# GRU recurrence kernel: output projection re-laid as 64 rows by 256 columns with split-K partials, its bias seeding and residual add rescheduled, x-projection pieces redistributed, and the carried z*h product handed across loop trips

A Trainium2 kernel in raw Bass, reviewed for correctness before it was run.

## The reference

~~~python
import numpy as np
import jax
import jax.numpy as jnp
def _softmax(x, axis=-1):
    return jax.nn.softmax(x, axis=axis)
def _gelu(x):
    return jax.nn.gelu(x, approximate=True)
def _silu(x):
    return jax.nn.silu(x)
def _sigmoid(x):
    return jax.nn.sigmoid(x)
def _layernorm(x, axis=-1, eps=1e-05):
    m = jnp.mean(x, axis=axis, keepdims=True)
    v = jnp.var(x, axis=axis, keepdims=True)
    return (x - m) / jnp.sqrt(v + eps)
def _scatter_add(tgt, idx, src, axis=0):
    return tgt.at[idx].add(src)
def _segment_sum(src, seg, n):
    return jax.ops.segment_sum(src, seg, n)
kernel_name = 'mk_cond_resid_d1_seqx_r4_8652c8'
def setup_inputs(seed: int=0):
    np.random.seed(seed)
    _w = jnp.asarray
    def _rec_inputs():
        import jax
        import jax.numpy as jnp
        _rk = jax.random.key(seed)
        x = 0.0001044 + 1 * jax.random.normal(jax.random.fold_in(_rk, 1), (32, 256, 256), jnp.float32)
        _lenS = 256 - jax.random.randint(jax.random.fold_in(_rk, 7), (32,), 0, max(1, 256 // 4) + 1, jnp.int32)
        _lenS2 = 256 - jax.random.randint(jax.random.fold_in(_rk, 8), (32,), 0, max(1, 256 // 4) + 1, jnp.int32)
        cond_1024 = 0.00141218 + 0.997886 * jax.random.normal(jax.random.fold_in(_rk, 11), (32, 256), jnp.float32)
        return (x, cond_1024)
    x, cond_1024 = _rec_inputs()
    def _L0_cond_setup():
        import jax, jax.numpy as jnp
        import numpy as np
        B, T, C = (64, 128, 256)
        key = jax.random.key(seed)
        ks = jax.random.split(key, 17)
        s_in = 1.0 / np.sqrt(C)
        def lin(kw, kb, fan_in):
            s = 1.0 / np.sqrt(fan_in)
            W = jax.random.uniform(kw, (C, fan_in), jnp.float32, -s, s)
            b = jax.random.uniform(kb, (C,), jnp.float32, -s, s)
            return (W, b)
        Wxz, bxz = lin(ks[0], ks[1], C)
        Whz, bhz = lin(ks[2], ks[3], C)
        Wxr, bxr = lin(ks[4], ks[5], C)
        Whr, bhr = lin(ks[6], ks[7], C)
        Wxh, bxh = lin(ks[8], ks[9], C)
        Whh, bhh = lin(ks[10], ks[11], C)
        Whq, bhq = lin(ks[12], ks[13], C)
        X = jax.random.normal(ks[14], (B, T, C), jnp.float32)
        h0 = jax.random.normal(ks[15], (B, C), jnp.float32)
        return {'X': X, 'h0': h0, 'Wxz': Wxz, 'bxz': bxz, 'Whz': Whz, 'bhz': bhz, 'Wxr': Wxr, 'bxr': bxr, 'Whr': Whr, 'bhr': bhr, 'Wxh': Wxh, 'bxh': bxh, 'Whh': Whh, 'bhh': bhh, 'Whq': Whq, 'bhq': bhq}
    _L0_cond_all = _L0_cond_setup()
    _L0_cond_in = {k: v for k, v in _L0_cond_all.items() if k in ('Wxz', 'bxz', 'Whz', 'bhz', 'Wxr', 'bxr', 'Whr', 'bhr', 'Wxh', 'bxh', 'Whh', 'bhh', 'Whq', 'bhq')}
    del _L0_cond_all
    return {'x': x, 'cond_1024': cond_1024, 'L0_cond_Wxz': _L0_cond_in['Wxz'], 'L0_cond_bxz': _L0_cond_in['bxz'], 'L0_cond_Whz': _L0_cond_in['Whz'], 'L0_cond_bhz': _L0_cond_in['bhz'], 'L0_cond_Wxr': _L0_cond_in['Wxr'], 'L0_cond_bxr': _L0_cond_in['bxr'], 'L0_cond_Whr': _L0_cond_in['Whr'], 'L0_cond_bhr': _L0_cond_in['bhr'], 'L0_cond_Wxh': _L0_cond_in['Wxh'], 'L0_cond_bxh': _L0_cond_in['bxh'], 'L0_cond_Whh': _L0_cond_in['Whh'], 'L0_cond_bhh': _L0_cond_in['bhh'], 'L0_cond_Whq': _L0_cond_in['Whq'], 'L0_cond_bhq': _L0_cond_in['bhq']}
def reference(x, cond_1024, L0_cond_Wxz, L0_cond_bxz, L0_cond_Whz, L0_cond_bhz, L0_cond_Wxr, L0_cond_bxr, L0_cond_Whr, L0_cond_bhr, L0_cond_Wxh, L0_cond_bxh, L0_cond_Whh, L0_cond_bhh, L0_cond_Whq, L0_cond_bhq):
    import jax
    import jax.numpy as jnp
    def _L0_cond_ref(X, h0, Wxz, bxz, Whz, bhz, Wxr, bxr, Whr, bhr, Wxh, bxh, Whh, bhh, Whq, bhq):
        import jax, jax.numpy as jnp
        import numpy as np
        B, T, C = (64, 128, 256)
        Xz = jnp.einsum('btc,hc->tbh', X, Wxz) + bxz
        Xr = jnp.einsum('btc,hc->tbh', X, Wxr) + bxr
        Xh = jnp.einsum('btc,hc->tbh', X, Wxh) + bxh
        def step(H, xs):
            xz, xr, xh = xs
            Z = jax.nn.sigmoid(xz + H @ Whz.T + bhz)
            R = jax.nn.sigmoid(xr + H @ Whr.T + bhr)
            H_tilda = jnp.tanh(xh + R * H @ Whh.T + bhh)
            H_new = Z * H + (1.0 - Z) * H_tilda
            Y = H_new @ Whq.T + bhq
            return (H_new, Y)
        _, Ys = jax.lax.scan(step, h0, (Xz, Xr, Xh))
        return jnp.transpose(Ys, (1, 0, 2))
    x = x + _L0_cond_ref(x, cond_1024, L0_cond_Wxz, L0_cond_bxz, L0_cond_Whz, L0_cond_bhz, L0_cond_Wxr, L0_cond_bxr, L0_cond_Whr, L0_cond_bhr, L0_cond_Wxh, L0_cond_bxh, L0_cond_Whh, L0_cond_bhh, L0_cond_Whq, L0_cond_bhq)
    return x
_drawn_inputs = setup_inputs
def setup_inputs(seed=0):
    import zlib
    import numpy as np
    out = dict(_drawn_inputs(seed))
    spreads = {}
    factors = {'L0_cond_bxz': 21.65,
     'L0_cond_Whz': 3.845,
     'L0_cond_bhz': 23.279,
     'L0_cond_Wxr': 8.0,
     'L0_cond_bxr': 64.0,
     'L0_cond_Whr': 40.972,
     'L0_cond_bhr': 64.0,
     'L0_cond_bxh': 3.155,
     'L0_cond_bhh': 3.53}
    for name, (base, spread) in spreads.items():
        noise = np.random.default_rng([zlib.crc32(name.encode()), seed]).standard_normal(out[name].shape)
        drawn = base * np.exp(spread * noise) if base else spread * noise
        out[name] = jnp.asarray(drawn.astype(out[name].dtype))
    for name, factor in factors.items():
        out[name] = (out[name] * factor).astype(out[name].dtype)
    return out
~~~

## The kernel before

This version passed the check below.

~~~python
import concourse.bass as bass
from concourse import mybir
from contextlib import ExitStack
B = 32
T = 256
C = 256
P = 128
K = C // P
NQ = P // B
CS = 2
NC = T // CS
W = CS * B
SLOTS = 2 * CS
NIT = NC // 2
PAD = 2
DMA = 16
R, N, Z = range(3)
ROUNDS = 24
WCOLS = 192
AHEAD = [((1, 0),)] + [((0, 0), (1, 0), (1, 1))] * (SLOTS - 1)
def gru_kernel(nc, xt, xr, h0t, wx, whz, whr, whh, whq, bxh, bq, out):
    fp32 = mybir.dt.float32
    bf16 = mybir.dt.bfloat16
    ALU = mybir.AluOpType
    ACT = mybir.ActivationFunctionType
    ctx = ExitStack()
    with ctx:
        def sb(name, shape, dt=fp32):
            return ctx.enter_context(nc.sbuf_tensor(name, shape, dt))
        def banks(name, n):
            return ctx.enter_context(nc.psum_tensor(name, [P, n, 512], fp32))
        def sem(name):
            return ctx.enter_context(nc.semaphore(name))
        wx_sb = sb("wx_sb", [P, 3, K, C])
        whz_sb = sb("whz_sb", [P, K, C])
        whr_sb = sb("whr_sb", [P, K, C])
        whh_sb = sb("whh_sb", [P, K, C])
        whq_sb = sb("whq_sb", [P, K, C])
        bxh_sb = sb("bxh_sb", [P, 2, K, 3])
        b_sb = sb("b_sb", [P, K, 3])
        bq_sb = sb("bq_sb", [P, P])
        ones_sb = sb("ones_sb", [P, WCOLS], bf16)
        act_warm = sb("act_warm", [1, 1])
        res_seen = sb("res_seen", [1, 1])
        xt_sb = sb("xt_sb", [P, 2, K, W])
        xres_sb = sb("xres_sb", [P, 2, P])
        o_sb = sb("o_sb", [P, 2, P])
        h_sb = sb("h_sb", [P, K, SLOTS, B])
        rh_sb = sb("rh_sb", [P, K, B])
        z_sb = sb("z_sb", [P, K, B])
        zh_sb = sb("zh_sb", [P, K, B])
        u_sb = sb("u_sb", [P, K, B])
        r_ps = banks("r_ps", K)
        c_ps = banks("c_ps", K)
        z_ps = [banks(f"z_ps{p}", 1) for p in range(2)]
        y_ps = [banks(f"y_ps{p}", 1) for p in range(2)]
        spare = slice(P, P + B)
        r_out = [[y_ps[1 - p][:, 0, spare], y_ps[p][:, 0, spare]] for p in range(2)]
        c_out = [[c_ps[:, 0, spare], z_ps[p][:, 0, spare]] for p in range(2)]
        s_wx = [sem(f"s_wx{gate}") for gate in (R, N, Z)]
        s_whz = sem("s_whz")
        s_whr = sem("s_whr")
        s_whh = sem("s_whh")
        s_whq = sem("s_whq")
        s_b = sem("s_b")
        s_bq = sem("s_bq")
        s_init = sem("s_init")
        s_xt = [sem(f"s_xt{p}") for p in range(2)]
        s_rows = [sem(f"s_rows{p}") for p in range(2)]
        s_ones = sem("s_ones")
        s_warm = sem("s_warm")
        s_bias = sem("s_bias")
        s_seed0 = sem("s_seed0")
        s_seed_r = sem("s_seed_r")
        s_seed_c = sem("s_seed_c")
        s_seed_z = sem("s_seed_z")
        s_seed_y = sem("s_seed_y")
        s_xt_used = sem("s_xt_used")
        s_r_ps = [sem(f"s_r_ps{o}") for o in range(K)]
        s_z_ps = sem("s_z_ps")
        s_c_ps = [sem(f"s_c_ps{o}") for o in range(K)]
        s_y_ps = sem("s_y_ps")
        s_r = [sem(f"s_r{o}") for o in range(K)]
        s_z = sem("s_z")
        s_c = [sem(f"s_c{o}") for o in range(K)]
        s_rh = [sem(f"s_rh{k}") for k in range(K)]
        s_u = [sem(f"s_u{k}") for k in range(K)]
        s_h = [sem(f"s_h{k}") for k in range(K)]
        s_zh = sem("s_zh")
        s_res = sem("s_res")
        block = ctx.enter_context(nc.Block())
        @block.sync
        def _(sp):
            sp.dma_start(xt_sb[:, 0], xt[PAD]).then_inc(s_xt[0], DMA)
            for gate in (R, N, Z):
                sp.dma_start(wx_sb[:, gate], wx[gate]).then_inc(s_wx[gate], DMA)
            sp.dma_start(xt_sb[:, 1], xt[PAD + 1]).then_inc(s_xt[1], DMA)
            sp.dma_start(bq_sb[:], bq).then_inc(s_bq, DMA)
            sp.dma_start(whq_sb[:], whq).then_inc(s_whq, DMA)
            for p in range(2):
                sp.dma_start(xres_sb[:, p], xr[p]).then_inc(s_rows[p], DMA)
            with sp.Fori(0, NIT) as i:
                for p in range(2):
                    c = i * 2 + p
                    sp.wait_ge(s_xt_used, c + 1)
                    sp.dma_start(xt_sb[:, p], xt[c + 2 + PAD]).then_inc(s_xt[p], DMA)
                    sp.wait_ge(s_res, c * CS + 2 * CS)
                    sp.dma_start(out[c], o_sb[:, p]).then_inc(s_rows[p], DMA)
                    sp.dma_start(xres_sb[:, p], xr[c + PAD]).then_inc(s_rows[p], DMA)
            for p in range(2):
                sp.wait_ge(s_res, (NC + p + 2) * CS)
                sp.dma_start(out[NC + p], o_sb[:, p]).then_inc(s_rows[p], DMA)
            for p in range(2):
                sp.wait_ge(s_xt[p], DMA * (NIT + 1))
                sp.wait_ge(s_rows[p], DMA * 2 * (NIT + 1))
        @block.scalar
        def _(act):
            act.dma_start(bxh_sb[:], bxh).then_inc(s_b, DMA)
            act.dma_start(h_sb[:, :, SLOTS - 1], h0t).then_inc(s_init, DMA)
            act.dma_start(whr_sb[:], whr).then_inc(s_whr, DMA)
            act.dma_start(whz_sb[:], whz).then_inc(s_whz, DMA)
            act.dma_start(whh_sb[:], whh).then_inc(s_whh, DMA)
            act.wait_ge(s_ones, 1)
            nc.scalar.activation(act_warm[:], ones_sb[0:1, 0:1], ACT.Sigmoid)
            def seed(ps, gate):
                return nc.scalar.copy(ps, b_sb[:, :, gate:gate + 1].to_broadcast([P, K, W]))
            def z_view(p):
                return z_ps[p][:, 0, 0:K * W].rearrange("p (o c) -> p o c", o=K)
            def seed_y(p):
                return nc.scalar.copy(y_ps[p][:, 0, 0:P], bq_sb[:])
            act.wait_ge(s_bias, 1)
            act.wait_ge(s_warm, 1)
            seed(r_ps[:, :, 0:W], R).then_inc(s_seed0, 1)
            seed(c_ps[:, :, 0:W], N).then_inc(s_seed0, 1)
            seed(c_ps[:, :, W:2 * W], N).then_inc(s_seed_c, CS)
            seed(z_view(0), Z).then_inc(s_seed0, 1)
            seed(z_view(1), Z).then_inc(s_seed_z, CS)
            act.wait_ge(s_warm, 2)
            act.wait_ge(s_bq, DMA)
            act.wait_ge(s_whq, DMA)
            seed_y(1).then_inc(s_seed_y, CS)
            with act.Fori(0, NIT) as i:
                for u in range(SLOTS):
                    t = i * SLOTS + u
                    p, s = divmod(u, CS)
                    here = slice(B * u, B * u + B)
                    for o in range(K):
                        act.wait_ge(s_r_ps[o], t + 1)
                        nc.scalar.activation(r_out[p][o], r_ps[:, o, here], ACT.Sigmoid).then_inc(s_r[o], 1)
                    if s == 0:
                        seed(r_ps[:, :, W * (1 - p):W * (1 - p) + W], R).then_inc(s_seed_r, CS)
                    act.wait_ge(s_z_ps, t + 1)
                    nc.scalar.activation(z_sb[:], z_view(p)[:, :, B * s:B * s + B], ACT.Sigmoid).then_inc(s_z, 1)
                    if s == CS - 1:
                        act.wait_ge(s_rh[1], t + 1)
                        seed_y(p).then_inc(s_seed_y, CS)
                    for o in range(K):
                        act.wait_ge(s_c_ps[o], t + 1)
                        nc.scalar.activation(c_out[p][o], c_ps[:, o, here], ACT.Tanh).then_inc(s_c[o], 1)
                    if s == CS - 1:
                        act.wait_ge(s_xt[p], (i + 2) * DMA)
                        act.wait_ge(s_c[1], t + 1)
                        act.wait_ge(s_u[0], t + 2)
                        seed(c_ps[:, :, W * p:W * p + W], N).then_inc(s_seed_c, CS)
                        act.wait_ge(s_u[1], t + 2)
                        seed(z_view(p), Z).then_inc(s_seed_z, CS)
        @block.vector
        def _(dve):
            nc.vector.memset(ones_sb[:], 1.0).then_inc(s_ones, 1)
            dve.wait_ge(s_b, DMA)
            nc.vector.tensor_tensor(b_sb[:], bxh_sb[:, 0], bxh_sb[:, 1], ALU.add).then_inc(s_bias, 1)
            dve.wait_ge(s_init, DMA)
            for k in range(K):
                nc.vector.memset(u_sb[:, k], 0.0).then_inc(s_u[k], 1)
                nc.vector.memset(h_sb[:, k, CS], 0.0).then_inc(s_h[k], 1)
            nc.vector.memset(res_seen[:], 0.0).then_inc(s_res, CS)
            def residual(p, chunk, row_dmas):
                dve.wait_ge(s_rows[p], row_dmas)
                dve.wait_ge(s_y_ps, chunk + PAD + 1)
                nc.vector.tensor_tensor(o_sb[:, p], y_ps[p][:, 0, 0:P], xres_sb[:, p], ALU.add).then_inc(s_res, CS)
            with dve.Fori(0, NIT) as i:
                for u in range(SLOTS):
                    t = i * SLOTS + u
                    p, s = divmod(u, CS)
                    old = h_sb[:, :, (u - 1) % SLOTS]
                    new = h_sb[:, :, u]
                    for k in range(K):
                        dve.wait_ge(s_r[k], t + 1)
                        if u > 0:
                            dve.wait_ge(s_h[k], t + 1)
                        nc.vector.tensor_tensor(rh_sb[:, k], r_out[p][k], old[:, k], ALU.mult).then_inc(s_rh[k], 1)
                    if s == 0:
                        residual(p, i * 2 + p - PAD, i * (2 * DMA) + DMA)
                    dve.wait_ge(s_z, t + 1)
                    nc.vector.tensor_tensor(zh_sb[:], z_sb[:], old, ALU.mult).then_inc(s_zh, 1)
                    for k in range(K):
                        dve.wait_ge(s_c[k], t + 1)
                        nc.vector.scalar_tensor_tensor(u_sb[:, k], z_sb[:, k], 1.0, c_out[p][k],
                                                       ALU.subtract, ALU.mult, reverse0=True).then_inc(s_u[k], 1)
                    dve.wait_ge(s_zh, t + 1)
                    for k in range(K):
                        dve.wait_ge(s_u[k], t + 2)
                        nc.vector.tensor_tensor(new[:, k], zh_sb[:, k], u_sb[:, k], ALU.add).then_inc(s_h[k], 1)
            for p in range(2):
                residual(p, NC + p - PAD, NIT * (2 * DMA) + DMA)
        @block.tensor
        def _(pe):
            def mm(ps, weights, moving, start=False, **kw):
                return nc.tensor.matmul(ps, weights, moving, start=start, stop=False, skip_group_check=True, **kw)
            def columns(ps, cols, w, k, o, moving, start=False):
                for j in range(NQ):
                    last = mm(ps[B * j:B * j + B, cols], w[:, k, P * o + B * j:P * o + B * j + B], moving,
                              start=start, tile_position=(0, B * j))
                return last
            def x_piece(p, gate, piece):
                o, k = divmod(piece, K)
                if gate == Z:
                    ps, cols = z_ps[p][:, 0], slice(W * o, W * o + W)
                else:
                    ps, cols = (r_ps if gate == R else c_ps)[:, o], slice(W * p, W * p + W)
                return columns(ps, cols, wx_sb[:, gate], k, o, xt_sb[:, p, k])
            def y_piece(p, k):
                for j in range(NQ):
                    half, step = divmod(j, CS)
                    last = mm(y_ps[p][B * j:B * j + B, 0, 0:P], h_sb[:, k, CS * p + step], whq_sb[:, k, P * half:P * half + P],
                              tile_position=(0, B * j))
                return last
            def r_part(u, k, o, moving):
                return columns(r_ps[:, o], slice(B * u, B * u + B), whr_sb, k, o, moving)
            warm_banks = [ps[:, o] for ps in (r_ps, c_ps) for o in range(K)]
            warm_banks += [ps[p][:, 0] for ps in (z_ps, y_ps) for p in range(2)]
            pe.wait_ge(s_ones, 1)
            for ps in warm_banks:
                warm = mm(ps[:, 0:P], ones_sb[:, 0:P], ones_sb[:, 0:P], start=True)
            warm.then_inc(s_warm, 1)
            other = y_ps[1][:, 0, 2 * P:2 * P + WCOLS]
            for n in range(ROUNDS):
                for j in range(NQ):
                    warm = mm(other[B * j:B * j + B], ones_sb[:, B * j:B * j + B], ones_sb[:], start=True,
                              tile_position=(0, B * j))
                if n == ROUNDS - 2:
                    warm.then_inc(s_y_ps, 1)
            warm.then_inc(s_warm, 1)
            pe.wait_ge(s_xt[0], DMA)
            for gate in (R, N, Z):
                pe.wait_ge(s_seed0, gate + 1)
                if gate == N:
                    pe.wait_ge(s_seed_c, CS)
                pe.wait_ge(s_wx[gate], DMA)
                for o in range(K):
                    for k in range(K):
                        ps = z_ps[0][:, 0, W * o:W * o + W] if gate == Z else (r_ps if gate == R else c_ps)[:, o, 0:W]
                        last = mm(ps, wx_sb[:, gate, k, P * o:P * o + P], xt_sb[:, 0, k])
            last.then_inc(s_xt_used, 1)
            pe.wait_ge(s_whr, DMA)
            pe.wait_ge(s_init, DMA)
            for k, o in AHEAD[0]:
                r_part(0, k, o, h_sb[:, k, SLOTS - 1])
            pe.wait_ge(s_whz, DMA)
            pe.wait_ge(s_whh, DMA)
            pe.wait_ge(s_xt[1], DMA)
            with pe.Fori(1, T + 1, SLOTS) as first:
                for u in range(SLOTS):
                    done = first + u if u else first
                    p, s = divmod(u, CS)
                    q = 1 - p
                    old = h_sb[:, :, (u - 1) % SLOTS]
                    pieces = (2 * s, 2 * s + 1)
                    if u == 0:
                        pe.wait_ge(s_u[1], done)
                        r_part(u, 1, 0, u_sb[:, 1])
                        pe.wait_ge(s_h[0], done)
                        r_part(u, 0, 0, old[:, 0]).then_inc(s_r_ps[0], 1)
                        r_part(u, 0, 1, old[:, 0])
                        pe.wait_ge(s_h[1], done)
                        r_part(u, 1, 1, old[:, 1]).then_inc(s_r_ps[1], 1)
                    else:
                        pe.wait_ge(s_u[0], done)
                        r_part(u, 0, 0, u_sb[:, 0])
                        pe.wait_ge(s_u[1], done)
                        r_part(u, 1, 0, u_sb[:, 1]).then_inc(s_r_ps[0], 1)
                        r_part(u, 1, 1, u_sb[:, 1])
                        pe.wait_ge(s_h[0], done)
                        r_part(u, 0, 1, old[:, 0]).then_inc(s_r_ps[1], 1)
                    if s == 0:
                        pe.wait_ge(s_seed_c, done)
                    x_piece(q, N, pieces[0])
                    if u > 0:
                        pe.wait_ge(s_h[1], done)
                    for o in range(K):
                        for k in range(K):
                            z_mm = columns(z_ps[p][:, 0], slice(W * o + B * s, W * o + B * s + B), whz_sb, k, o, old[:, k])
                    z_mm.then_inc(s_z_ps, 1)
                    x_piece(q, N, pieces[1])
                    if s == 0:
                        pe.wait_ge(s_seed_z, done)
                    x_piece(q, Z, pieces[0])
                    for k in range(K):
                        pe.wait_ge(s_rh[k], done)
                        for o in range(K):
                            c_mm = columns(c_ps[:, o], slice(B * u, B * u + B), whh_sb, k, o, rh_sb[:, k])
                            if k == K - 1:
                                c_mm.then_inc(s_c_ps[o], 1)
                    x_piece(q, Z, pieces[1])
                    if s == 0:
                        pe.wait_ge(s_seed_r, done)
                    for piece in pieces:
                        x_mm = x_piece(q, R, piece)
                    if s == CS - 1:
                        x_mm.then_inc(s_xt_used, 1)
                    pe.wait_ge(s_zh, done)
                    for k, o in AHEAD[(u + 1) % SLOTS]:
                        r_part((u + 1) % SLOTS, k, o, zh_sb[:, k])
                    if s == 0:
                        pe.wait_ge(s_seed_y, done)
                    y_mm = y_piece(q, s)
                    if s == CS - 1:
                        y_mm.then_inc(s_y_ps, 1)
            pe.wait_ge(s_seed_y, T + 1)
            for k in range(K):
                pe.wait_ge(s_h[k], T + 1)
            for k in range(K):
                y_mm = y_piece(1, k)
            y_mm.then_inc(s_y_ps, 1)
def kernel(x, cond_1024, L0_cond_Wxz, L0_cond_bxz, L0_cond_Whz, L0_cond_bhz, L0_cond_Wxr, L0_cond_bxr,
           L0_cond_Whr, L0_cond_bhr, L0_cond_Wxh, L0_cond_bxh, L0_cond_Whh, L0_cond_bhh, L0_cond_Whq,
           L0_cond_bhq):
    import numpy as np
    import concourse.bacc as bacc
    from concourse.bass_utils import run_bass_kernel_spmd
    def contraction_first(w):
        return np.asarray(w).T.reshape(K, P, C).transpose(1, 0, 2)
    x = np.asarray(x)
    def gate_biases(*b):
        return np.stack([np.asarray(v) for v in b]).reshape(3, K, P).transpose(2, 1, 0)
    chunks = x.transpose(2, 1, 0).reshape(K, P, NC, W).transpose(2, 1, 0, 3)
    rows = x.reshape(B, NC, CS, K, P).transpose(1, 3, 2, 0, 4).reshape(NC, P, P)
    arrays = {
        "xt": np.pad(chunks, ((PAD, PAD), (0, 0), (0, 0), (0, 0))),
        "xr": np.pad(rows, ((PAD, 0), (0, 0), (0, 0))),
        "h0t": np.asarray(cond_1024).T.reshape(K, P, B).transpose(1, 0, 2),
        "wx": np.stack([contraction_first(w) for w in (L0_cond_Wxr, L0_cond_Wxh, L0_cond_Wxz)]),
        "whz": contraction_first(L0_cond_Whz),
        "whr": contraction_first(L0_cond_Whr),
        "whh": contraction_first(L0_cond_Whh),
        "whq": contraction_first(L0_cond_Whq),
        "bxh": np.stack([gate_biases(L0_cond_bxr, L0_cond_bxh, L0_cond_bxz),
                         gate_biases(L0_cond_bhr, L0_cond_bhh, L0_cond_bhz)], axis=1),
        "bq": np.repeat(np.asarray(L0_cond_bhq).reshape(K, P), CS * B, axis=0),
    }
    nc = bacc.Bacc("TRN2", target_bir_lowering=False, num_devices=1)
    args, feed = [], {}
    for name, a in arrays.items():
        a = np.ascontiguousarray(a)
        feed[f"in_{name}_dram"] = a
        args.append(nc.dram_tensor(f"in_{name}_dram", a.shape, mybir.dt.from_np(a.dtype),
                                   kind="ExternalInput").ap())
    args.append(nc.dram_tensor("out_dram", (NC + PAD, P, P), mybir.dt.float32, kind="ExternalOutput").ap())
    gru_kernel(nc, *args)
    r = run_bass_kernel_spmd(nc, [feed], core_ids=[0])
    rows = r.results[0]["out_dram"][PAD:]
    return rows.reshape(NC, K, CS, B, P).transpose(3, 0, 2, 1, 4).reshape(B, T, C)
~~~

## The change

The output projection now runs once per two-step chunk as four column-tiled matmuls with a 256-wide moving operand. The two contraction halves land on partitions 0–63 and 64–127, and the vector engine adds them to the residual in two halves on consecutive steps. Every step, including the first of a loop trip, now builds the reset gate from `zh` plus `u`; `s_zh_pass` hands `zh` over the back edge. The x-projection pieces are spread by the tables `AT_R`, `AT_Z` and `AT_N` so that the tensor engine works during the waits of the recurrence.

~~~diff
--- before.py
+++ after.py
@@ -16,9 +16,13 @@
 DMA = 16
 R, N, Z = range(3)
 ROUNDS = 24
 WCOLS = 192
-AHEAD = [((1, 0),)] + [((0, 0), (1, 0), (1, 1))] * (SLOTS - 1)
+ROWS = CS * B
+AHEAD = ((0, 0), (1, 0), (1, 1))
+AT_R = ((N, 0),), ((N, 2),)
+AT_Z = ((N, 1), (Z, 0)), ((N, 3), (Z, 3))
+AT_N = ((Z, 1), (Z, 2), (R, 0), (R, 1), (R, 2)), ((R, 3),)
 def gru_kernel(nc, xt, xr, h0t, wx, whz, whr, whh, whq, bxh, bq, out):
     fp32 = mybir.dt.float32
     bf16 = mybir.dt.bfloat16
     ALU = mybir.AluOpType
@@ -37,15 +41,15 @@
         whh_sb = sb("whh_sb", [P, K, C])
         whq_sb = sb("whq_sb", [P, K, C])
         bxh_sb = sb("bxh_sb", [P, 2, K, 3])
         b_sb = sb("b_sb", [P, K, 3])
-        bq_sb = sb("bq_sb", [P, P])
-        ones_sb = sb("ones_sb", [P, WCOLS], bf16)
+        bq_sb = sb("bq_sb", [P, C])
+        ones_sb = sb("ones_sb", [P, C], bf16)
         act_warm = sb("act_warm", [1, 1])
         res_seen = sb("res_seen", [1, 1])
         xt_sb = sb("xt_sb", [P, 2, K, W])
-        xres_sb = sb("xres_sb", [P, 2, P])
-        o_sb = sb("o_sb", [P, 2, P])
+        xres_sb = sb("xres_sb", [ROWS, 2, C])
+        o_sb = sb("o_sb", [ROWS, 2, C])
         h_sb = sb("h_sb", [P, K, SLOTS, B])
         rh_sb = sb("rh_sb", [P, K, B])
         z_sb = sb("z_sb", [P, K, B])
         zh_sb = sb("zh_sb", [P, K, B])
@@ -53,10 +57,10 @@
         r_ps = banks("r_ps", K)
         c_ps = banks("c_ps", K)
         z_ps = [banks(f"z_ps{p}", 1) for p in range(2)]
         y_ps = [banks(f"y_ps{p}", 1) for p in range(2)]
-        spare = slice(P, P + B)
-        r_out = [[y_ps[1 - p][:, 0, spare], y_ps[p][:, 0, spare]] for p in range(2)]
+        spare, behind_y = slice(P, P + B), slice(C, C + B)
+        r_out = [[y_ps[1 - p][:, 0, behind_y], y_ps[p][:, 0, behind_y]] for p in range(2)]
         c_out = [[c_ps[:, 0, spare], z_ps[p][:, 0, spare]] for p in range(2)]
         s_wx = [sem(f"s_wx{gate}") for gate in (R, N, Z)]
         s_whz = sem("s_whz")
         s_whr = sem("s_whr")
@@ -86,8 +90,10 @@
         s_rh = [sem(f"s_rh{k}") for k in range(K)]
         s_u = [sem(f"s_u{k}") for k in range(K)]
         s_h = [sem(f"s_h{k}") for k in range(K)]
         s_zh = sem("s_zh")
+        s_zh_pass = sem("s_zh_pass")
+        s_half = sem("s_half")
         s_res = sem("s_res")
         block = ctx.enter_context(nc.Block())
         @block.sync
         def _(sp):
@@ -126,9 +132,9 @@
                 return nc.scalar.copy(ps, b_sb[:, :, gate:gate + 1].to_broadcast([P, K, W]))
             def z_view(p):
                 return z_ps[p][:, 0, 0:K * W].rearrange("p (o c) -> p o c", o=K)
             def seed_y(p):
-                return nc.scalar.copy(y_ps[p][:, 0, 0:P], bq_sb[:])
+                return nc.scalar.copy(y_ps[p][:, 0, 0:C], bq_sb[:])
             act.wait_ge(s_bias, 1)
             act.wait_ge(s_warm, 1)
             seed(r_ps[:, :, 0:W], R).then_inc(s_seed0, 1)
             seed(c_ps[:, :, 0:W], N).then_inc(s_seed0, 1)
@@ -137,9 +143,8 @@
             seed(z_view(1), Z).then_inc(s_seed_z, CS)
             act.wait_ge(s_warm, 2)
             act.wait_ge(s_bq, DMA)
             act.wait_ge(s_whq, DMA)
-            seed_y(1).then_inc(s_seed_y, CS)
             with act.Fori(0, NIT) as i:
                 for u in range(SLOTS):
                     t = i * SLOTS + u
                     p, s = divmod(u, CS)
@@ -150,21 +155,23 @@
                     if s == 0:
                         seed(r_ps[:, :, W * (1 - p):W * (1 - p) + W], R).then_inc(s_seed_r, CS)
                     act.wait_ge(s_z_ps, t + 1)
                     nc.scalar.activation(z_sb[:], z_view(p)[:, :, B * s:B * s + B], ACT.Sigmoid).then_inc(s_z, 1)
-                    if s == CS - 1:
-                        act.wait_ge(s_rh[1], t + 1)
-                        seed_y(p).then_inc(s_seed_y, CS)
                     for o in range(K):
                         act.wait_ge(s_c_ps[o], t + 1)
                         nc.scalar.activation(c_out[p][o], c_ps[:, o, here], ACT.Tanh).then_inc(s_c[o], 1)
-                    if s == CS - 1:
+                    if s == 0:
+                        act.wait_ge(s_res, t + CS)
+                        seed_y(1 - p).then_inc(s_seed_y, CS)
+                    else:
                         act.wait_ge(s_xt[p], (i + 2) * DMA)
                         act.wait_ge(s_c[1], t + 1)
                         act.wait_ge(s_u[0], t + 2)
                         seed(c_ps[:, :, W * p:W * p + W], N).then_inc(s_seed_c, CS)
                         act.wait_ge(s_u[1], t + 2)
                         seed(z_view(p), Z).then_inc(s_seed_z, CS)
+            act.wait_ge(s_res, T + CS)
+            seed_y(1).then_inc(s_seed_y, CS)
         @block.vector
         def _(dve):
             nc.vector.memset(ones_sb[:], 1.0).then_inc(s_ones, 1)
             dve.wait_ge(s_b, DMA)
@@ -172,38 +179,50 @@
             dve.wait_ge(s_init, DMA)
             for k in range(K):
                 nc.vector.memset(u_sb[:, k], 0.0).then_inc(s_u[k], 1)
                 nc.vector.memset(h_sb[:, k, CS], 0.0).then_inc(s_h[k], 1)
+            nc.vector.tensor_copy(zh_sb[:], h_sb[:, :, SLOTS - 1]).then_inc(s_zh_pass, 1)
             nc.vector.memset(res_seen[:], 0.0).then_inc(s_res, CS)
-            def residual(p, chunk, row_dmas):
+            def residual_half0(p, row_dmas):
                 dve.wait_ge(s_rows[p], row_dmas)
-                dve.wait_ge(s_y_ps, chunk + PAD + 1)
-                nc.vector.tensor_tensor(o_sb[:, p], y_ps[p][:, 0, 0:P], xres_sb[:, p], ALU.add).then_inc(s_res, CS)
+                nc.vector.tensor_tensor(o_sb[:, p], y_ps[p][0:ROWS, 0, 0:C], xres_sb[:, p], ALU.add).then_inc(s_half, CS)
+            def residual_half1(p, count):
+                dve.wait_ge(s_half, count)
+                nc.vector.tensor_tensor(o_sb[:, p], y_ps[p][ROWS:P, 0, 0:C], o_sb[:, p], ALU.add).then_inc(s_res, CS)
             with dve.Fori(0, NIT) as i:
                 for u in range(SLOTS):
                     t = i * SLOTS + u
                     p, s = divmod(u, CS)
                     old = h_sb[:, :, (u - 1) % SLOTS]
                     new = h_sb[:, :, u]
                     for k in range(K):
                         dve.wait_ge(s_r[k], t + 1)
-                        if u > 0:
-                            dve.wait_ge(s_h[k], t + 1)
+                        dve.wait_ge(s_h[k], t + 1)
                         nc.vector.tensor_tensor(rh_sb[:, k], r_out[p][k], old[:, k], ALU.mult).then_inc(s_rh[k], 1)
                     if s == 0:
-                        residual(p, i * 2 + p - PAD, i * (2 * DMA) + DMA)
+                        residual_half0(p, i * (2 * DMA) + DMA)
+                    else:
+                        residual_half1(p, t + 1)
                     dve.wait_ge(s_z, t + 1)
-                    nc.vector.tensor_tensor(zh_sb[:], z_sb[:], old, ALU.mult).then_inc(s_zh, 1)
+                    if u == SLOTS - 1:
+                        zh_seen, zh_count = s_zh_pass, t + 2
+                        nc.vector.tensor_tensor(zh_sb[:], z_sb[:], old, ALU.mult).then_inc(s_zh_pass, SLOTS)
+                    else:
+                        zh_seen, zh_count = s_zh, t + 1
+                        nc.vector.tensor_tensor(zh_sb[:], z_sb[:], old, ALU.mult).then_inc(
+                            s_zh, 2 if u == SLOTS - 2 else 1)
                     for k in range(K):
                         dve.wait_ge(s_c[k], t + 1)
                         nc.vector.scalar_tensor_tensor(u_sb[:, k], z_sb[:, k], 1.0, c_out[p][k],
                                                        ALU.subtract, ALU.mult, reverse0=True).then_inc(s_u[k], 1)
-                    dve.wait_ge(s_zh, t + 1)
+                    dve.wait_ge(zh_seen, zh_count)
                     for k in range(K):
                         dve.wait_ge(s_u[k], t + 2)
                         nc.vector.tensor_tensor(new[:, k], zh_sb[:, k], u_sb[:, k], ALU.add).then_inc(s_h[k], 1)
             for p in range(2):
-                residual(p, NC + p - PAD, NIT * (2 * DMA) + DMA)
+                dve.wait_ge(s_y_ps, NC + p + 1)
+                residual_half0(p, NIT * (2 * DMA) + DMA)
+                residual_half1(p, (NC + p + 1) * CS)
         @block.tensor
         def _(pe):
             def mm(ps, weights, moving, start=False, **kw):
                 return nc.tensor.matmul(ps, weights, moving, start=start, stop=False, skip_group_check=True, **kw)
@@ -218,26 +237,28 @@
                     ps, cols = z_ps[p][:, 0], slice(W * o, W * o + W)
                 else:
                     ps, cols = (r_ps if gate == R else c_ps)[:, o], slice(W * p, W * p + W)
                 return columns(ps, cols, wx_sb[:, gate], k, o, xt_sb[:, p, k])
-            def y_piece(p, k):
+            def y_rows(p):
                 for j in range(NQ):
-                    half, step = divmod(j, CS)
-                    last = mm(y_ps[p][B * j:B * j + B, 0, 0:P], h_sb[:, k, CS * p + step], whq_sb[:, k, P * half:P * half + P],
+                    k, step = divmod(j, CS)
+                    last = mm(y_ps[p][B * j:B * j + B, 0, 0:C], h_sb[:, k, CS * p + step], whq_sb[:, k],
                               tile_position=(0, B * j))
                 return last
             def r_part(u, k, o, moving):
                 return columns(r_ps[:, o], slice(B * u, B * u + B), whr_sb, k, o, moving)
             warm_banks = [ps[:, o] for ps in (r_ps, c_ps) for o in range(K)]
-            warm_banks += [ps[p][:, 0] for ps in (z_ps, y_ps) for p in range(2)]
+            warm_banks += [ps[:, 0] for ps in z_ps]
             pe.wait_ge(s_ones, 1)
             for ps in warm_banks:
                 warm = mm(ps[:, 0:P], ones_sb[:, 0:P], ones_sb[:, 0:P], start=True)
+            for ps in y_ps:
+                warm = mm(ps[:, 0, 0:C], ones_sb[:, 0:P], ones_sb[:], start=True)
             warm.then_inc(s_warm, 1)
-            other = y_ps[1][:, 0, 2 * P:2 * P + WCOLS]
+            other = y_ps[1][:, 0, C:C + WCOLS]
             for n in range(ROUNDS):
                 for j in range(NQ):
-                    warm = mm(other[B * j:B * j + B], ones_sb[:, B * j:B * j + B], ones_sb[:], start=True,
+                    warm = mm(other[B * j:B * j + B], ones_sb[:, B * j:B * j + B], ones_sb[:, 0:WCOLS], start=True,
                               tile_position=(0, B * j))
                 if n == ROUNDS - 2:
                     warm.then_inc(s_y_ps, 1)
             warm.then_inc(s_warm, 1)
@@ -253,10 +274,8 @@
                         last = mm(ps, wx_sb[:, gate, k, P * o:P * o + P], xt_sb[:, 0, k])
             last.then_inc(s_xt_used, 1)
             pe.wait_ge(s_whr, DMA)
             pe.wait_ge(s_init, DMA)
-            for k, o in AHEAD[0]:
-                r_part(0, k, o, h_sb[:, k, SLOTS - 1])
             pe.wait_ge(s_whz, DMA)
             pe.wait_ge(s_whh, DMA)
             pe.wait_ge(s_xt[1], DMA)
             with pe.Fori(1, T + 1, SLOTS) as first:
@@ -264,65 +283,54 @@
                     done = first + u if u else first
                     p, s = divmod(u, CS)
                     q = 1 - p
                     old = h_sb[:, :, (u - 1) % SLOTS]
-                    pieces = (2 * s, 2 * s + 1)
                     if u == 0:
-                        pe.wait_ge(s_u[1], done)
-                        r_part(u, 1, 0, u_sb[:, 1])
-                        pe.wait_ge(s_h[0], done)
-                        r_part(u, 0, 0, old[:, 0]).then_inc(s_r_ps[0], 1)
-                        r_part(u, 0, 1, old[:, 0])
-                        pe.wait_ge(s_h[1], done)
-                        r_part(u, 1, 1, old[:, 1]).then_inc(s_r_ps[1], 1)
-                    else:
-                        pe.wait_ge(s_u[0], done)
-                        r_part(u, 0, 0, u_sb[:, 0])
-                        pe.wait_ge(s_u[1], done)
-                        r_part(u, 1, 0, u_sb[:, 1]).then_inc(s_r_ps[0], 1)
-                        r_part(u, 1, 1, u_sb[:, 1])
-                        pe.wait_ge(s_h[0], done)
-                        r_part(u, 0, 1, old[:, 0]).then_inc(s_r_ps[1], 1)
+                        pe.wait_ge(s_zh_pass, done)
+                        for k, o in AHEAD:
+                            r_part(u, k, o, zh_sb[:, k])
+                    pe.wait_ge(s_u[0], done)
+                    r_part(u, 0, 0, u_sb[:, 0])
+                    pe.wait_ge(s_u[1], done)
+                    r_part(u, 1, 0, u_sb[:, 1]).then_inc(s_r_ps[0], 1)
+                    r_part(u, 1, 1, u_sb[:, 1])
+                    pe.wait_ge(s_h[0], done)
+                    r_part(u, 0, 1, old[:, 0]).then_inc(s_r_ps[1], 1)
                     if s == 0:
                         pe.wait_ge(s_seed_c, done)
-                    x_piece(q, N, pieces[0])
-                    if u > 0:
-                        pe.wait_ge(s_h[1], done)
+                    for gate, piece in AT_R[s]:
+                        x_piece(q, gate, piece)
+                    pe.wait_ge(s_h[1], done)
                     for o in range(K):
                         for k in range(K):
                             z_mm = columns(z_ps[p][:, 0], slice(W * o + B * s, W * o + B * s + B), whz_sb, k, o, old[:, k])
                     z_mm.then_inc(s_z_ps, 1)
-                    x_piece(q, N, pieces[1])
-                    if s == 0:
-                        pe.wait_ge(s_seed_z, done)
-                    x_piece(q, Z, pieces[0])
+                    for gate, piece in AT_Z[s]:
+                        if s == 0 and gate == Z:
+                            pe.wait_ge(s_seed_z, done)
+                        x_piece(q, gate, piece)
                     for k in range(K):
                         pe.wait_ge(s_rh[k], done)
                         for o in range(K):
                             c_mm = columns(c_ps[:, o], slice(B * u, B * u + B), whh_sb, k, o, rh_sb[:, k])
                             if k == K - 1:
                                 c_mm.then_inc(s_c_ps[o], 1)
-                    x_piece(q, Z, pieces[1])
-                    if s == 0:
-                        pe.wait_ge(s_seed_r, done)
-                    for piece in pieces:
-                        x_mm = x_piece(q, R, piece)
+                    for n, (gate, piece) in enumerate(AT_N[s]):
+                        if s == 0 and n == 2:
+                            pe.wait_ge(s_seed_r, done)
+                        x_mm = x_piece(q, gate, piece)
                     if s == CS - 1:
                         x_mm.then_inc(s_xt_used, 1)
-                    pe.wait_ge(s_zh, done)
-                    for k, o in AHEAD[(u + 1) % SLOTS]:
-                        r_part((u + 1) % SLOTS, k, o, zh_sb[:, k])
-                    if s == 0:
                         pe.wait_ge(s_seed_y, done)
-                    y_mm = y_piece(q, s)
-                    if s == CS - 1:
-                        y_mm.then_inc(s_y_ps, 1)
+                        y_rows(q).then_inc(s_y_ps, 1)
+                    if u < SLOTS - 1:
+                        pe.wait_ge(s_zh, done)
+                        for k, o in AHEAD:
+                            r_part(u + 1, k, o, zh_sb[:, k])
             pe.wait_ge(s_seed_y, T + 1)
             for k in range(K):
                 pe.wait_ge(s_h[k], T + 1)
-            for k in range(K):
-                y_mm = y_piece(1, k)
-            y_mm.then_inc(s_y_ps, 1)
+            y_rows(1).then_inc(s_y_ps, 1)
 def kernel(x, cond_1024, L0_cond_Wxz, L0_cond_bxz, L0_cond_Whz, L0_cond_bhz, L0_cond_Wxr, L0_cond_bxr,
            L0_cond_Whr, L0_cond_bhr, L0_cond_Wxh, L0_cond_bxh, L0_cond_Whh, L0_cond_bhh, L0_cond_Whq,
            L0_cond_bhq):
     import numpy as np
@@ -333,9 +341,9 @@
     x = np.asarray(x)
     def gate_biases(*b):
         return np.stack([np.asarray(v) for v in b]).reshape(3, K, P).transpose(2, 1, 0)
     chunks = x.transpose(2, 1, 0).reshape(K, P, NC, W).transpose(2, 1, 0, 3)
-    rows = x.reshape(B, NC, CS, K, P).transpose(1, 3, 2, 0, 4).reshape(NC, P, P)
+    rows = x.reshape(B, NC, CS, C).transpose(1, 2, 0, 3).reshape(NC, ROWS, C)
     arrays = {
         "xt": np.pad(chunks, ((PAD, PAD), (0, 0), (0, 0), (0, 0))),
         "xr": np.pad(rows, ((PAD, 0), (0, 0), (0, 0))),
         "h0t": np.asarray(cond_1024).T.reshape(K, P, B).transpose(1, 0, 2),
@@ -345,18 +353,18 @@
         "whh": contraction_first(L0_cond_Whh),
         "whq": contraction_first(L0_cond_Whq),
         "bxh": np.stack([gate_biases(L0_cond_bxr, L0_cond_bxh, L0_cond_bxz),
                          gate_biases(L0_cond_bhr, L0_cond_bhh, L0_cond_bhz)], axis=1),
-        "bq": np.repeat(np.asarray(L0_cond_bhq).reshape(K, P), CS * B, axis=0),
+        "bq": np.pad(np.repeat(np.asarray(L0_cond_bhq).reshape(1, C), ROWS, axis=0), ((0, P - ROWS), (0, 0))),
     }
     nc = bacc.Bacc("TRN2", target_bir_lowering=False, num_devices=1)
     args, feed = [], {}
     for name, a in arrays.items():
         a = np.ascontiguousarray(a)
         feed[f"in_{name}_dram"] = a
         args.append(nc.dram_tensor(f"in_{name}_dram", a.shape, mybir.dt.from_np(a.dtype),
                                    kind="ExternalInput").ap())
-    args.append(nc.dram_tensor("out_dram", (NC + PAD, P, P), mybir.dt.float32, kind="ExternalOutput").ap())
+    args.append(nc.dram_tensor("out_dram", (NC + PAD, ROWS, C), mybir.dt.float32, kind="ExternalOutput").ap())
     gru_kernel(nc, *args)
     r = run_bass_kernel_spmd(nc, [feed], core_ids=[0])
     rows = r.results[0]["out_dram"][PAD:]
-    return rows.reshape(NC, K, CS, B, P).transpose(3, 0, 2, 1, 4).reshape(B, T, C)
+    return rows.reshape(NC, CS, B, C).transpose(2, 0, 1, 3).reshape(B, T, C)
~~~

## The check

The check is the build for the chip, then a run in the instruction-level simulator with its race detector on. The run must end, and the outputs must be finite and agree with the reference within bounds. The ways it can end:

A. it passes
B. a data race: two accesses to the same memory (SBUF, PSUM or DRAM) that nothing orders, a PSUM bank conflict among them
C. a semaphore race: a wait that different increments can meet, or an increment or clear that is not ordered with a wait and can change what the wait sees
D. deadlock or hang: instructions wait on each other for ever, whether the build finds the cycle, the simulator stops, or the run times out
E. NaN or inf turns up in an output or on the way
F. wrong values: finite, but they differ from the reference by more than the check allows
G. a read of memory that was never written or still holds another tile's data, or an access out of bounds
H. the build refuses the kernel: no space, an operand or instruction that the hardware rules do not allow, or a check of the builder such as low-precision accumulation
I. the chip stops the program with an error

## The review, before the run

**y banks, PE to DVE (least trusted).** `residual_half0` no longer waits on `s_y_ps` inside the loop.
- `y_ps[0]` is written at u=3 of the previous trip and read at u=0. `y_ps[1]` is written at u=1 and read at u=2.
- Before the read, DVE waits `s_r[1] >= t + 1`. ACT raises that after `s_r_ps[1]`, which comes from a PE matmul issued later than `y_rows`. Matmuls complete in program order (the Trainium skill, "TensorE: Matmul & The Clock Gate"). `columns` already relied on this by putting the increment on the last of four.
- Tail: `s_y_ps` is 1 + 128 = 129 after the loop and 130 at the end. The waits are 129 and 130.

**y banks, seed.** `s_res` starts at 2. It becomes 4i+4 at u=1 and 4i+6 at u=3.
- `act.wait_ge(s_res, t + CS)` asks 4i+2 before seeding `y_ps[1]` and 4i+4 before seeding `y_ps[0]`. Each is exactly the last `residual_half1` of that bank. The final wait is 258, which is met at u=3 of the last trip.
- `s_seed_y` is 4i+2 then 4i+4, against PE waits of the same values. The last wait, 257, needs the post-loop seed (258).

**y banks, r_out sharing.** A seed of `y_ps[1-p]` follows `s_c_ps[1]`, hence `s_rh`, so DVE's read of `r_out[p][0]` is over. `y_rows(q)` follows `s_rh` too. `residual_half1(p)` reads `y_ps[p]` while PE writes `y_ps[1-p]`. The next ACT write into `y_ps[p]` needs `s_r_ps[0]`, hence `s_u[1]`, which DVE raises after that read. No bank has two unordered engines.

**Written bits.** The warm-up now covers 0:C. The `other` rounds use `start=True` and clear the bits of `y_ps[1]`, so the first `y_rows(1)` overwrites its seed. That result is dummy row `out[1]`, dropped by `[PAD:]`, and it sets the bits for later chunks. `y_ps[0]` keeps its bits. The dummy `out[0]` reads finite warm-up values.

**zh handoff.** `s_zh` is 4i+1, 4i+2, 4i+4 against PE waits 4i+1, 4i+2, 4i+3. `s_zh_pass` is 1, then 4i+5, against PE's 4i+1 at u=0 and DVE's `t + 2` = 4i+5 at u=3. Overwriting `zh_sb` needs `s_z`, which follows PE's `AHEAD` reads. In trip 0, `zh` = h0 and `u` = 0, so the removed pre-loop part is covered.

**r terms.** For o=0, both k get zh and u. For o=1, k=1 gets zh and u, and k=0 gets `old[:, 0]`. No term is missing or doubled.

**x pieces.** N, Z and R each occur once as 0–3. n == 2 in `AT_N[0]` is R0, the first r write after the seed. Z3 and N3 precede R3, which carries `s_xt_used`. R3 at s=1 follows `s_rh[1]`, so ACT has read `r_ps[1]`.

**h slots.** `y_rows` at u=1 reads slots 2 and 3; at u=3 it reads 0 and 1. Rewriting a slot needs `s_c`, from a later PE instruction. The first trip sees the memset slot 2 and h0.

**Output buffers.** `s_half` is 4i+2 and 4i+4 against `t + 1`; the tail is 258 and 260. Reuse of `o_sb` and `xres_sb` waits for `i * 32 + 16` on `s_rows`, both DMAs of the previous trip. SP's `s_res` waits still name the second half. Final totals are 1040 and 2080.

**Deadlock.** Every new wait is on an earlier step's work, except DVE's `s_zh_pass` wait at u=3 and the waits after the loop; no cycle found.

**Layout.** Partition 32j+b holds k = j//2, step = j%2. `rows`, `bq` (zeros in the lower half) and the final transpose agree.

**Build.** `residual_half1` takes a PSUM input at partition 64 and an SBUF input at 0. The start-partition refusal compares SBUF inputs only (the Trainium skill, "VectorE: DVE Perf Modes"). The output of 256 fp32 fits one bank, and `behind_y` ends at 288.

**Numerics.** The split at u=0 is the one other steps already used.

Chances: A 88, B 4, C 2, D 2, E 0.5, F 1.5, G 0.5, H 1, I 0.5.
Forecast: A

## The result

The version passed the check. It also gave the right result on a Trainium2 chip.

## Why

The version passed in the simulator with the race detector on, and it gave the right result on a chip. No run with a part left out is shown, so every slip below is worked out from the code and not run.

**Residual read without `s_y_ps`.** `residual_half0` in the loop waits only on `s_rows[p]`. The order with the matmuls comes from `dve.wait_ge(s_r[k], t + 1)` just above it.
- ACT raises `s_r[1]` after `s_r_ps[1]`, which sits on a matmul that PE issues after `y_rows` of the step before. Matmuls complete in issue order, so the projection has landed.
- After the loop no such chain exists, and the code waits directly with `dve.wait_ge(s_y_ps, NC + p + 1)`. The counts are 129 and 130, from one warm-up increment, 128 in the loop and one after it.
- Moving the in-loop read ahead of the `s_r` waits would lose the order.

**Old state at u=0.** The old code skipped the `s_h` wait at u=0, because PE had waited for `s_h[0]` before it raised `s_r_ps[0]` and for `s_h[1]` before it raised `s_r_ps[1]`. Now, at u=0, PE raises `s_r_ps[0]` with no wait for `old`, and `s_r_ps[1]` with a wait for `old[:, 0]` alone. The now unconditional `dve.wait_ge(s_h[k], t + 1)` restores the order. Keeping `if u > 0` would leave a DVE read of `old` dependent on a DVE write with no wait for that write. The Trainium skill ("VectorE: DVE Perf Modes") says the drain after a Vector instruction does not make such a read safe; its stale reads were measured between consecutive instructions, and here one other instruction would lie between.

**The two zh semaphores.** `s_zh` gains 1, 1 and 2 at u=0, 1, 2, so it grows by four a trip and meets waits of `t + 1`. `s_zh_pass` starts at 1 and gains four at u=3, so PE's wait of 4i+1 at u=0 and DVE's of 4i+5 at u=3 are both exact. With 1 in place of that 2, `s_zh` would be 3 after trip 0 and 4 at u=0 of trip 1. There DVE's own wait asks for 5, so it would stop for ever.

**Warm-up width.** The first projection into `y_ps[0]` is `y_rows(0)` at u=3 of trip 0, after a seed at u=2. It must add, so the bits of columns 0–255 must be set. The matmul `mm(ps[:, 0, 0:C], ones_sb[:, 0:P], ones_sb[:], start=True)` sets them. The same matmul gives the dummy residual at u=0 of trip 0 something written to read. Left at `0:P`, columns 128–255 would be unwritten at that read, and chunk 0 would later lose its bias there. In `y_ps[1]` the `other` rounds clear the bits, but the first projection there belongs to `out[1]`, which `[PAD:]` drops.

**Seed against residual.** `act.wait_ge(s_res, t + CS)` asks 4i+2 at u=0 and 4i+4 at u=2. Those are the second halves read from `y_ps[1]` at u=3 of the trip before and from `y_ps[0]` at u=1. In trip 0 the first count comes from the `res_seen` memset instead. PE then waits for 4i+2 and 4i+4 on `s_seed_y`, exactly the values the seeds reach.

**Layout.** `k, step = divmod(j, CS)` puts both steps of contraction half 0 on partitions 0–63 and of half 1 on 64–127. Adding the halves therefore pairs equal step and batch. The `bq` pad gives zeros to partitions 64–127, so the bias enters once. Had `bq` been repeated over all 128 rows, it would have been counted twice.

The evidence does not settle which chain of waits the race detector credited for each pair, nor whether the `s_res` wait in ACT is needed. The chain from DVE through `s_u`, PE and `s_r_ps` seems to give the same order.

## On a chip

The check's race detector covers PSUM bank conflicts, so the pass means that it reported no unordered accesses to one bank. A simulator pass may still leave open whether a kernel depends on `has_written` bits left by an earlier kernel. Here a Trainium2 run did give the right result, and by the code each bank's first matmul has `start=True`, so no inherited bits are used. How the timing would vary over many runs rests on nothing shown.

## The review in hindsight

The forecast was right. The step marked least trusted held up: finding that the missing `s_y_ps` wait is replaced by "a PE matmul issued later than `y_rows`", and then counting the tail, where the code waits directly. The counts for `s_zh`, `s_zh_pass`, `s_res` and `s_seed_y` agree with the code.

There is one real gap. The review never discusses the dropped `if u > 0` before `dve.wait_ge(s_h[k], t + 1)`. The new order of the reset-gate matmuls at u=0 takes away the ordering the old code had through `s_r`, so this wait became necessary. A slip there would have left a read unordered, and "Every new wait is on an earlier step's work" covers it only against deadlock, not against a race.

The written-bits paragraph says the warm-up "now covers 0:C" but does not say what the old width would have done to the first trip's read of `y_ps[0]` or to chunk 0.

## What to carry to other kernels

When a rewrite drops a wait or reorders what a producer waits for, list every reader that was ordered through that wait, and find the line that orders it now, including the first step of a trip and the code after the loop. When a semaphore is split across a loop's back edge, check that each part still grows by the same amount per trip as the waits do. When an accumulated PSUM region grows wider, check that the matmul that sets its written bits, and gives early reads their data, grows with it.
